# A change to a kernel

A Trainium2 kernel in Tile for eight cores. Each change is traced through the code before it is run; then its result is given, and at the end why.

## The inputs

From the reference program:

~~~python
kernel_name = 'mk_flamingo_gated_d1_seqx_r4_439fe1'
~~~

The reference program's inputs, by name, type and shape, before any split over the cores:

~~~text
x: bfloat16 [8, 256, 512]
ctx_2048: bfloat16 [8, 256, 512]
g_xattn: bfloat16 [1]
g_ffn: bfloat16 [1]
L0_xattn_Wq: bfloat16 [1024, 512]
L0_xattn_Wk: bfloat16 [512, 128]
L0_xattn_Wv: bfloat16 [512, 128]
L0_xattn_Wsk: bfloat16 [512, 128]
L0_xattn_Wsv: bfloat16 [512, 128]
L0_xattn_Wo: bfloat16 [512, 512]
L0_ffn_w_router: bfloat16 [512, 128]
L0_ffn_w_gate: bfloat16 [512, 2048]
L0_ffn_w_up: bfloat16 [512, 2048]
L0_ffn_w_down: bfloat16 [256, 512]
L0_ffn_amplitudes: bfloat16 [128, 8, 2]
L0_ffn_expert_scale: bfloat16 [128]
L0_ffn_shared_w_gate: bfloat16 [512, 512]
L0_ffn_shared_w_up: bfloat16 [512, 512]
L0_ffn_shared_w_down: bfloat16 [512, 512]
~~~

## The kernel

This version passes the check below.

~~~python
import numpy as np
import ml_dtypes
import concourse.bass as bass
import concourse.tile as tile
from concourse import mybir
BF = mybir.dt.bfloat16
F32 = mybir.dt.float32
ALU = mybir.AluOpType
ACTF = mybir.ActivationFunctionType
AX = mybir.AxisListType
P = 128
T = 256
HID = 512
NKV = 8
G = 4
D = 16
BIG = 1e30
QW = 512
KB = (slice(0, 4), slice(2, 8))
KW = (256, 384)
CORES = ("core_a", "core_b", "hbm")
def input_shard_spec():
    return {"x": (CORES, None, None), "ctx_2048": (CORES, None, None)}
def _bf(a):
    return np.asarray(a, np.float32).astype(ml_dtypes.bfloat16)
def _split(a):
    hi = _bf(a).astype(np.float32)
    lo = _bf(np.asarray(a, np.float64) - hi).astype(np.float32)
    return hi, lo
def _tables():
    q = np.arange(T)
    qb, qi = q // 32, q % 32
    slopes = 2.0 ** (-8.0 * np.arange(32) / 32)
    hi, lo = _split(slopes)
    se = hi + lo
    qa = np.zeros((16, NKV, 8, G, 32), np.float32)
    h = np.arange(32).reshape(NKV, 1, G, 1)
    pos = np.arange(T).reshape(1, 8, 1, 32) - 128.0
    qa[0] = np.broadcast_to(hi[h], qa[0].shape)
    qa[1] = np.broadcast_to(lo[h], qa[1].shape)
    sh, sl = _split(-se[h] * pos)
    qa[2], qa[3] = np.broadcast_to(sh, qa[0].shape), np.broadcast_to(sl, qa[0].shape)
    for b in range(8):
        qa[5 + b, :, b] = 1.0
    qm = np.zeros((3, 32, T), np.float32)
    r = np.arange(32)[:, None]
    for c in range(3):
        diag = (qb % 3 == c)[None, :] & (qi[None, :] < r)
        far = ((qb - 2) % 3 == c)[None, :] & (qi[None, :] >= r)
        qm[c] = diag | far
    k = np.arange(T)
    kb = k // 32
    ka = np.zeros((16, T), np.float32)
    ka[0] = ka[1] = k - 128.0
    ka[2] = ka[3] = 1.0
    ka[4] = 1.0
    for b in range(8):
        ka[5 + b] = np.where((b < kb) | (b > kb + 2), -BIG, 0.0)
    km = np.zeros((3, 32, T), np.float32)
    for c in range(3):
        km[c] = np.where((kb % 3 == c)[None, :] & ((k % 32)[None, :] == r), -BIG, 0.0)
    two = lambda a: np.repeat(a.reshape(-1, 8, 1, 32), 2, axis=2)
    rows = []
    for t in range(2):
        q_ = qa.reshape(16, NKV, 2, 4 * G * 32)[:, :, t]
        k_ = np.broadcast_to(two(ka)[:, KB[t]].reshape(16, 1, -1), (16, NKV, KW[t]))
        rows.append(_bf(np.concatenate([q_, k_], axis=2).reshape(16, -1)))
    return (
        *rows,
        _bf(np.concatenate([qm.reshape(96, T), two(km).reshape(96, 2 * T)], axis=1)),
        _bf(np.eye(P)),
    )
def kernel(tc: tile.TileContext, ins: dict, outs: list) -> None:
    nc = tc.nc
    r0_n, r1_n, m_n, id_n = _tables()
    r_d = [nc.inline_tensor(r0_n, name="tab_r0"), nc.inline_tensor(r1_n, name="tab_r1")]
    m_d = nc.inline_tensor(m_n, name="tab_m")
    id_d = nc.inline_tensor(id_n, name="tab_id")
    with (
        tc.sbuf_pool(name="const", bufs=1) as cp,
        tc.sbuf_pool(name="work", bufs=2) as wp,
        tc.psum_pool(name="big", bufs=2) as pb,
        tc.psum_pool(name="mid", bufs=4) as ps,
    ):
        every = cp.tile([P, 8, 2, HID], BF, name="every")
        with (
            tc.collective(replica_groups=[list(range(8))], shared_outs=[every[:]], sems=3) as cc,
            tc.manual_schedule(),
        ):
            _body(tc, ins, outs[0], cc, every, cp, wp, pb, ps, (r_d, m_d, id_d))
def _body(tc, ins, out, cc, every, cp, wp, pb, ps, tabs):
    nc = tc.nc
    r_d, m_d, id_d = tabs
    pc4 = lambda ap: ap.rearrange("(p c) n -> p c n", c=4)
    cp4 = lambda ap: ap.rearrange("(c p) n -> p c n", p=P)
    mhalf = cp.tile([P, 2], F32, name="mhalf")
    warm = cp.tile([P, 512], BF, name="warm")
    wtmp = cp.tile([P, 1], F32, name="wtmp")
    xin = cp.tile([P, 2, HID], BF, name="xin")
    cin = cp.tile([P, 2, HID], BF, name="cin")
    ident = cp.tile([P, P], BF, name="ident")
    wsk = cp.tile([P, 4, P], BF, name="wsk")
    wk = cp.tile([P, 4, P], BF, name="wk")
    wsv = cp.tile([P, 4, P], BF, name="wsv")
    wv = cp.tile([P, 4, P], BF, name="wv")
    wq = cp.tile([P, 8, HID], BF, name="wq")
    m_sb = cp.tile([P, 3 * T], BF, name="m_sb")
    qm_sb, km_sb = m_sb[:, 0:T], m_sb[:, T : 3 * T]
    QK = [cp.tile([P, NKV, QW + KW[t]], BF, name="QK%d" % t) for t in range(2)]
    qk = [cp.tile([P, QW + KW[t]], BF, name="qk%d" % t) for t in range(2)]
    wo = cp.tile([P, 4, HID], BF, name="wo")
    wr = cp.tile([P, 4, P], BF, name="wr")
    wg = cp.tile([P, 4, 2048], BF, name="wg")
    wu = cp.tile([P, 4, 2048], BF, name="wu")
    sg = cp.tile([P, 4, HID], BF, name="sg")
    su = cp.tile([P, 4, HID], BF, name="su")
    sd = cp.tile([P, 4, HID], BF, name="sd")
    wd = cp.tile([P, 2, HID], BF, name="wd")
    gx = cp.tile([P, 1], BF, name="gx")
    gf = cp.tile([P, 1], BF, name="gf")
    amp = cp.tile([P, 8, 2], BF, name="amp")
    esc = cp.tile([P, 1], BF, name="esc")
    PT = [cp.tile([P, NKV, G, w], BF, name="PT%d" % w) for w in (256, 384)]
    PT32 = [a[:].bitcast(F32) for a in PT]
    V = cp.tile([P, 4, NKV, D + 1], BF, name="V")
    rows_x = lambda name, t: ins[name][0, t * P : (t + 1) * P]
    put_r = lambda t: nc.sync.dma_start(out=QK[t][112:128].rearrange("p g n -> p (g n)"), in_=r_d[t][:, :])
    nc.sync.dma_start(out=xin[:, 0], in_=rows_x("x", 0))
    nc.sync.dma_start(out=ident[:], in_=id_d[:, :])
    nc.sync.dma_start(out=cin[:, 0], in_=rows_x("ctx_2048", 0))
    nc.sync.dma_start(out=xin[:, 1], in_=rows_x("x", 1))
    nc.sync.dma_start(out=wq[:, 0:4], in_=pc4(ins["L0_xattn_Wq"][0:HID]))
    nc.sync.dma_start(out=wq[:, 4:8], in_=pc4(ins["L0_xattn_Wq"][HID:]))
    nc.sync.dma_start(out=wsk[:], in_=pc4(ins["L0_xattn_Wsk"][:, :]))
    nc.sync.dma_start(out=wk[:], in_=pc4(ins["L0_xattn_Wk"][:, :]))
    nc.sync.dma_start(out=cin[:, 1], in_=rows_x("ctx_2048", 1))
    put_r(0)
    nc.sync.dma_start(out=wsv[:], in_=pc4(ins["L0_xattn_Wsv"][:, :]))
    nc.sync.dma_start(out=wv[:], in_=pc4(ins["L0_xattn_Wv"][:, :]))
    put_r(1)
    nc.sync.dma_start(out=gx[:], in_=ins["g_xattn"][:].unsqueeze(0).to_broadcast([P, 1]))
    nc.sync.dma_start(out=gf[:], in_=ins["g_ffn"][:].unsqueeze(0).to_broadcast([P, 1]))
    nc.sync.dma_start(out=amp[:], in_=ins["L0_ffn_amplitudes"][:, :, :])
    nc.sync.dma_start(out=esc[:], in_=ins["L0_ffn_expert_scale"][:].unsqueeze(1))
    nc.gpsimd.dma_start(out=m_sb[0:96], in_=m_d[:, :])
    nc.vector.memset(mhalf[:], -0.5)
    nc.vector.memset(warm[:], 0.0)
    nc.vector.memset(PT32[1][:, :, :, 64:96], 0.0)
    nc.vector.memset(PT32[1][:, :, :, 160:192], 0.0)
    nc.gpsimd.memset(V[:, :, :, D : D + 1], 1.0)
    nc.gpsimd.memset(PT32[0][:, :, :, 0:32], 0.0)
    nc.scalar.activation(wtmp[:], mhalf[:, 0:1], ACTF.Exp)
    def warm_pe(n):
        pw0 = ps.tile([P, 512], F32, name="mid")
        for i in range(n):
            nc.tensor.matmul(pw0[:], warm[:, 0:P], warm[:], start=True, stop=True)
    warm_pe(7)
    def ln_stats(src):
        mv = wp.tile([P, 2], F32, name="mv")
        rs = wp.tile([P, 1], F32, name="rs")
        sts = wp.tile([P, 6], F32, name="st")
        nc.vector.bn_stats(sts[:], src)
        nc.vector.bn_aggr(mv[:], sts[:])
        nc.vector.tensor_scalar(rs[:], mv[:, 1:2], 1e-5, None, ALU.add)
        nc.gpsimd.tensor_tensor(rs[:], rs[:], mhalf[:, 0:1], ALU.pow)
        return mv, rs
    def ln_apply(dst, src, mv, rs):
        nc.vector.tensor_scalar(dst, src, mv[:, 0:1], rs[:], ALU.subtract, ALU.mult)
    def transpose4(dst, src, eng, inter):
        pt = ps.tile([P, 4, P], BF, name="mid")
        v = src.rearrange("q (p c) -> q c p", c=4) if inter else src.rearrange("q (c p) -> q c p", c=4)
        for c in range(4):
            nc.tensor.transpose(pt[:, c], v[:, c], ident[:])
        copy = nc.scalar.copy if eng is nc.scalar else eng.tensor_copy
        src = pt[:] if len(dst.shape) == 3 else pt[:].rearrange("p c (b k) -> p c b k", k=32)
        copy(dst, src)
    actT = cp.tile([P, 8, 2 * T], BF, name="actT")
    for u in range(2):
        nc.gpsimd.memset(
            actT[:, 4 * u : 4 * u + 4].bitcast(F32).rearrange("p c (b s k) -> p c b s k", s=2, k=16)[:, :, :, 1 - u], 0.0
        )
    def act_blocks(c, s, t):
        return actT[:, c].rearrange("p c (b s k) -> p c b s k", s=2, k=32)[:, :, 4 * t : 4 * t + 4, s]
    xn = cp.tile([P, 2, HID], BF, name="xn")
    wqp = cp.tile([P, 8, G, P], BF, name="wqp")
    def permute_wq(c):
        nc.vector.tensor_copy(
            wqp[:, c].rearrange("p j (g d) -> p g j d", d=D),
            wq[:, c].rearrange("p (g j d) -> p g j d", g=NKV, j=G),
        )
    def consts(eng, t, g):
        copy = eng.copy if eng is nc.scalar else eng.tensor_copy
        copy(
            QK[t][0:96, g, 0:QW].rearrange("p (b j i) -> p b j i", j=G, i=32),
            qm_sb[0:96, t * P : (t + 1) * P].rearrange("p (b i) -> p b i", i=32).unsqueeze(2).to_broadcast([96, 4, G, 32]),
        )
        copy(QK[t][0:96, g, QW:], km_sb[0:96, 64 * KB[t].start : 64 * KB[t].stop])
    def put_qk(q, t, g):
        q.dma_start(out=QK[t][96:112, g], in_=qk[t][16 * g : 16 * g + 16])
    pqs = {}
    def proj_q(t, c):
        if c == 0:
            pqs[t] = [pb.tile([P, 2, 512], F32, name="big") for _ in range(2)]
        for j in range(G):
            nc.tensor.matmul(
                pqs[t][j // 2][:, j % 2, 0:P],
                wqp[:, c, j],
                act_blocks(slice(c, c + 1), c // 4, t)[:, 0],
                start=(c == 0),
                stop=(c == 7),
            )
    def evac_q(t):
        for h in range(2):
            dst = qk[t][:, 0:QW].rearrange("p (b j i) -> p j b i", j=G, i=32)[:, 2 * h : 2 * h + 2]
            src = pqs[t][h][:, :, 0:P].rearrange("p j (b i) -> p j b i", i=32)
            if h or t:
                nc.scalar.mul(dst, src, 0.25)
            else:
                nc.vector.tensor_scalar(dst, src, 0.25, None, ALU.mult)
    kps = {}
    def proj_k(s, w, t):
        pk = kps[s, t] = ps.tile([P, P], F32, name="mid")
        for c in range(4):
            nc.tensor.matmul(
                pk[:], w[:, c], act_blocks(slice(4 * s + c, 4 * s + c + 1), s, t)[:, 0], start=(c == 0), stop=(c == 3)
            )
    def evac_k(s, t, u):
        copy = nc.scalar.copy if s == 0 or t == 1 else nc.vector.tensor_copy
        dst = qk[u][:, QW:].rearrange("p (b s k) -> p b s k", s=2, k=32)[:, :, s]
        v = kps[s, t][:].rearrange("p (b k) -> p b k", k=32)
        if u == 0:
            copy(dst, v)
        elif t == 0:
            copy(dst[:, 0:2], v[:, 2:4])
        else:
            copy(dst[:, 2:6], v)
    ctx_c, x_c = slice(0, 4), slice(4, 8)
    lns = [ln_stats(xin[:, t]) for t in range(2)]
    transpose4(act_blocks(ctx_c, 0, 0), cin[:, 0], nc.scalar, True)
    for t in range(2):
        ln_apply(xn[:, t], xin[:, t], *lns[t])
    transpose4(act_blocks(x_c, 1, 0), xn[:, 0], nc.scalar, True)
    for c in range(8):
        permute_wq(c)
        proj_q(0, c)
    proj_k(0, wsk, 0)
    proj_k(1, wk, 0)
    for g in range(4, 8):
        consts(nc.gpsimd, 0, g)
    evac_q(0)
    evac_k(0, 0, 0)
    evac_k(1, 0, 0)
    for g in range(4):
        put_qk(nc.sync, 0, g)
        put_qk(nc.gpsimd, 0, g + 4)
    nc.sync.dma_start(out=wr[:], in_=pc4(ins["L0_ffn_w_router"][:, :]))
    for h in range(2):
        nc.sync.dma_start(out=wo[:, 2 * h : 2 * h + 2], in_=cp4(ins["L0_xattn_Wo"][256 * h : 256 * h + 256]))
    evac_k(0, 0, 1)
    consts(nc.vector, 0, 0)
    transpose4(act_blocks(ctx_c, 0, 1), cin[:, 1], nc.scalar, True)
    evac_k(1, 0, 1)
    proj_k(0, wsk, 1)
    consts(nc.vector, 0, 1)
    transpose4(act_blocks(x_c, 1, 1), xn[:, 1], nc.scalar, True)
    for c in range(4):
        proj_q(1, c)
    for g in range(2, 4):
        consts(nc.vector, 0, g)
    for g in range(6, 8):
        consts(nc.vector, 1, g)
    def proj_v(kb):
        pv = ps.tile([P, P], F32, name="mid")
        for c in range(8):
            nc.tensor.matmul(
                pv[:], actT[:, c, kb * P : (kb + 1) * P], (wsv, wv)[c // 4][:, c % 4], start=(c == 0), stop=(c == 7)
            )
        nc.scalar.copy(V[:, kb, :, 0:D], pv[:].rearrange("p (g d) -> p g d", d=D))
    loads = []
    def load_cols(dst, src, c0):
        for c in (c0, c0 + 256):
            loads.append((dst[:, :, c : c + 256], pc4(src[:, c : c + 256])))
    load_cols(wg, ins["L0_ffn_w_gate"], 0)
    load_cols(wu, ins["L0_ffn_w_up"], 0)
    for n in range(1, 4):
        load_cols(wg, ins["L0_ffn_w_gate"], 512 * n)
        load_cols(wu, ins["L0_ffn_w_up"], 512 * n)
    load_cols(sg, ins["L0_ffn_shared_w_gate"], 0)
    load_cols(su, ins["L0_ffn_shared_w_up"], 0)
    loads.append((wd[:], cp4(ins["L0_ffn_w_down"][:, :])))
    for h in range(2):
        loads.append((sd[:, 2 * h : 2 * h + 2], cp4(ins["L0_ffn_shared_w_down"][256 * h : 256 * h + 256])))
    def load(n=1):
        for _ in range(min(n, len(loads))):
            o, i_ = loads.pop(0)
            nc.gpsimd.dma_start(out=o, in_=i_)
    load(2)
    consts(nc.gpsimd, 1, 0)
    Mx = cp.tile([P, 2, NKV, 4], BF, name="Mx")
    def row_max(t, g, pr):
        w = 128 if t == 0 and pr == 0 else 192
        pt = pb.tile([P, 2, 512], F32, name="big") if t == 0 and 2 <= g < 6 and pr else ps.tile([P, 2, 256], F32, name="mid")
        for i in range(2):
            b = 2 * pr + i
            kb = max(0, 4 * t + b - 2) - KB[t].start
            nc.tensor.matmul(
                pt[:, i, 0:w],
                QK[t][:, g, b * P : (b + 1) * P],
                QK[t][:, g, QW + 64 * kb : QW + 64 * kb + w],
                start=True,
                stop=True,
            )
        nc.vector.tensor_reduce(Mx[:, t, g, 2 * pr : 2 * pr + 2], pt[:, :, 0:w], AX.X, ALU.max, negate=True)
    mTs = [cp.tile([8, P], BF, name="mT%d" % i) for i in range(4)]
    def put_max(t, gp):
        pm = ps.tile([8, P], BF, name="mid")
        nc.tensor.transpose(pm[:], Mx[:, t, 2 * gp : 2 * gp + 2].rearrange("p g b -> p (g b)"), ident[:])
        mT = mTs[gp]
        nc.scalar.copy(mT[:], pm[:])
        for u in range(2):
            nc.sync.dma_start(
                out=QK[t][116:117, 2 * gp + u, 0:QW].rearrange("p (b n) -> p b n", b=4), in_=mT[4 * u : 4 * u + 4]
            )
    def probs(t, g):
        pt = pb.tile([P, 1024], F32, name="big")
        v = pt[:, 512:].rearrange("p (j u n) -> p u j n", j=G, u=2)
        w = pt[:, 0:768].rearrange("p (u j n) -> p u j n", j=G, u=3)
        if t == 0:
            pieces = ((1, 2, 2, w[:, 0]), (0, 0, 2, w[:, 1]), (0, 2, 2, w[:, 2]))
        else:
            pieces = ((2, 0, 4, pt[:, 0:512].rearrange("p (j n) -> p j n", j=G)), (3, 2, 2, v[:, 0]), (1, 0, 2, v[:, 1]))
        for kb, b0, nb, o in pieces:
            nc.tensor.matmul(
                o.rearrange("p j (b i) -> p j b i", i=32),
                QK[t][:, g, QW + P * (kb - t) : QW + P * (kb - t + 1)],
                QK[t][:, g, b0 * P : (b0 + nb) * P].rearrange("p (b j i) -> p j b i", j=G, i=32),
                start=True,
                stop=True,
            )
        if t == 0:
            nc.scalar.activation(PT[0][:, g, :, 64:].rearrange("p j (u n) -> p u j n", u=3), w, ACTF.Exp)
        else:
            nc.scalar.activation(
                PT[1][:, g].rearrange("p j (u n) -> p u j n", u=2)[:, :, :, 0:P],
                pt[:].rearrange("p (u j n) -> p u j n", u=2, j=G),
                ACTF.Exp,
            )
    on = [cp.tile([P, 32, D], BF, name="on%d" % t) for t in range(2)]
    po = {}
    def pv_mm(t, g):
        slots = ((0, 128), (1, 0)) if t == 0 else ((1, 256), (2, 0), (3, 128))
        if g % 2 == 0:
            po[t] = ps.tile([P, 8, 17], F32, name="mid")
        for j in range(G):
            for i, (kb, s0) in enumerate(slots):
                nc.tensor.matmul(
                    po[t][:, (g % 2) * 4 + j],
                    PT[t][:, g, j, s0 : s0 + P],
                    V[:, kb, g],
                    start=(i == 0),
                    stop=(i == len(slots) - 1),
                )
        if g % 2:
            rc = wp.tile([P, 8, 1], F32, name="rc")
            nc.vector.reciprocal(rc[:], po[t][:, :, 16:17])
            u = g // 2
            nc.vector.tensor_tensor(
                on[t][:, 8 * u : 8 * u + 8], po[t][:, :, 0:16], rc[:].to_broadcast([P, 8, 16]), ALU.mult
            )
    tgx = cp.tile([P, 1], F32, name="tgx")
    tgf = cp.tile([P, 1], F32, name="tgf")
    mixs = cp.tile([P, 8], BF, name="mixs")
    x1 = [cp.tile([P, HID], F32, name="x1_%d" % t) for t in range(2)]
    xT = [cp.tile([P, 4, P], BF, name="xT%d" % t) for t in range(2)]
    oT = [actT[:, 4 * t : 4 * t + 4, 0:P] for t in range(2)]
    st = {}
    def post_a(t):
        transpose4(oT[t], on[t][:].rearrange("p h d -> p (h d)"), nc.vector if t == 0 else nc.scalar, False)
    def post_b(t):
        pw = ps.tile([P, HID], F32, name="mid")
        for c in range(4):
            nc.tensor.matmul(pw[:], oT[t][:, c], wo[:, c], start=(c == 0), stop=(c == 3))
        nc.vector.scalar_tensor_tensor(x1[t][:], pw[:], tgx[:], xin[:, t], ALU.mult, ALU.add)
        st[t] = ln_stats(x1[t][:])
    def post_c(t):
        ln_apply(xn[:, t], x1[t][:], *st[t])
    def post_d(t):
        transpose4(xT[t][:], xn[:, t], nc.vector if t == 0 else nc.scalar, True)
    dg = [cp.tile([P, 8, P], BF, name="dg%d" % t) for t in range(2)]
    rt = [{}, {}]
    def router_a(t):
        f = lambda n, w, d=F32: wp.tile([P, w], d, name=n)
        pl = ps.tile([P, P], F32, name="mid")
        for c in range(4):
            nc.tensor.matmul(pl[:], xT[t][:, c], wr[:, c], start=(c == 0), stop=(c == 3))
        r = rt[t]
        r.update(lg=f("lg", P), t8=f("t8", 8), nm=f("nm", 1), ex=f("ex", P), zs=f("zs", 1), e4=f("e4", 4), s4=f("s4", 1))
        nc.vector.tensor_copy(r["lg"][:], pl[:])
        nc.vector.max(r["t8"][:], r["lg"][:])
        nc.vector.tensor_scalar(r["nm"][:], r["t8"][:, 0:1], -1.0, None, ALU.mult)
        nc.scalar.activation(r["ex"][:], r["lg"][:], ACTF.Exp, bias=r["nm"][:], accum_out=r["zs"][:])
        nc.scalar.activation(r["e4"][:], r["t8"][:, 0:4], ACTF.Exp, bias=r["nm"][:], accum_out=r["s4"][:])
    def router_b(t):
        r = rt[t]
        lr = wp.tile([P, P], F32, name="lr")
        cf = wp.tile([P, P], BF, name="cf")
        rd = wp.tile([P, 1], F32, name="rd")
        nc.vector.memset(r["t8"][:, 4:8], 3e38)
        nc.vector.match_replace(lr[:], r["t8"][:], r["lg"][:], -3e38)
        nc.vector.tensor_tensor(lr[:], lr[:], r["lg"][:], ALU.not_equal)
        nc.vector.tensor_tensor(cf[:], lr[:], r["ex"][:], ALU.mult)
        nc.vector.scalar_tensor_tensor(rd[:], r["zs"][:], 1e-8, r["s4"][:], ALU.mult, ALU.add)
        nc.vector.reciprocal(rd[:], rd[:])
        r.update(cf=cf, rd=rd)
    def router_c(t):
        r = rt[t]
        pc = ps.tile([P, P], BF, name="mid")
        nc.tensor.transpose(pc[:], r["cf"][:], ident[:])
        cT = wp.tile([P, P], BF, name="cT")
        nc.scalar.copy(cT[:], pc[:])
        r.update(cT=cT)
    def router_d(t):
        r = rt[t]
        pk8 = ps.tile([P, 8], F32, name="mid")
        nc.tensor.matmul(pk8[:], r["cT"][:], mixs[:], start=True, stop=True)
        c8 = wp.tile([P, 8], F32, name="c8")
        nc.vector.tensor_scalar(c8[:], pk8[:], r["rd"][:], 1.0 if t else 0.5, ALU.mult, ALU.mult)
        for k in range(8):
            eng = nc.gpsimd if k >= (3 if t == 0 else 4) else nc.vector
            eng.tensor_scalar(dg[t][:, k], ident[:], c8[:, k : k + 1], None, ALU.mult)
    def mix_table():
        sq = cp.tile([P, 8, 2], F32, name="sq")
        p8 = cp.tile([P, 8], F32, name="p8")
        p1 = cp.tile([P, 1], F32, name="p1")
        nc.vector.tensor_tensor(sq[:], amp[:], amp[:], ALU.mult)
        nc.vector.tensor_tensor(p8[:], sq[:, :, 0], sq[:, :, 1], ALU.add)
        nc.vector.reduce_sum(p1[:], p8[:], axis=AX.X)
        nc.vector.tensor_scalar(p1[:], p1[:], 1e-8, None, ALU.add)
        nc.vector.reciprocal(p1[:], p1[:])
        nc.vector.tensor_tensor(p1[:], p1[:], esc[:], ALU.mult)
        nc.vector.tensor_scalar(mixs[:], p8[:], p1[:], None, ALU.mult)
    mine = cp.tile([P, 2, HID], BF, name="mine")
    bs = [wq[:, 4 * t : 4 * t + 4].rearrange("p c n -> p (c n)") for t in range(2)]
    sb = [cp.tile([P, 4, P], BF, name="sb%d" % t) for t in range(2)]
    mx = [cp.tile([P, 2, P], BF, name="mx%d" % t) for t in range(2)]
    def block(t, n, between=None):
        s = slice(512 * n, 512 * (n + 1))
        x = xT[t]
        pg = pb.tile([P, 2, 512], F32, name="big")
        for c in range(4):
            nc.tensor.matmul(pg[:, 0], x[:, c], wg[:, c, s], start=(c == 0), stop=(c == 3))
        for c in range(4):
            nc.tensor.matmul(pg[:, 1], x[:, c], wu[:, c, s], start=(c == 0), stop=(c == 3))
        if between:
            between()
        sl = wp.tile([P, 512], BF, name="sl")
        if t:
            nc.scalar.activation(sl[:], pg[:, 0], ACTF.Silu)
        else:
            nc.scalar.activation(sl[:], pg[:, 0], ACTF.Tanh, scale=0.5)
            up = wp.tile([P, 512], BF, name="up")
            nc.scalar.copy(up[:], pg[:, 1])
            nc.vector.scalar_tensor_tensor(sl[:], sl[:], 1.0, pg[:, 0], ALU.add, ALU.mult)
        nc.vector.tensor_tensor(bs[t][:, s], sl[:], pg[:, 1] if t else up[:], ALU.mult)
    def shared(t, hf):
        pg = ps.tile([P, 2, 256], F32, name="mid")
        for u, w in ((0, sg), (1, su)):
            for i in range(2):
                ii = 2 * hf + i
                for c in range(4):
                    nc.tensor.matmul(
                        pg[:, u, i * P : (i + 1) * P],
                        w[:, c, ii * P : (ii + 1) * P],
                        xT[t][:, c],
                        start=(c == 0),
                        stop=(c == 3),
                    )
        sl = wp.tile([P, 256], BF, name="sl2")
        dst = sb[t][:, 2 * hf : 2 * hf + 2].rearrange("p i q -> p (i q)")
        if t:
            nc.scalar.activation(sl[:], pg[:, 0], ACTF.Silu)
            nc.vector.tensor_tensor(dst, sl[:], pg[:, 1], ALU.mult)
        else:
            nc.scalar.activation(sl[:], pg[:, 0], ACTF.Tanh, scale=0.5)
            nc.vector.scalar_tensor_tensor(sl[:], sl[:], 1.0, pg[:, 0], ALU.add, ALU.mult)
            nc.vector.scalar_tensor_tensor(dst, sl[:], 0.5, pg[:, 1], ALU.mult, ALU.mult)
    def mix(t):
        pm = ps.tile([P, 2, P], F32, name="mid")
        for ih in range(2):
            for k in range(8):
                nc.tensor.matmul(
                    pm[:, ih],
                    bs[t][:, k * 256 + ih * P : k * 256 + (ih + 1) * P],
                    dg[t][:, k],
                    start=(k == 0),
                    stop=(k == 7),
                )
        (nc.scalar.copy if t else nc.vector.tensor_copy)(mx[t][:], pm[:])
    def down(t, cols):
        w = cols.stop - cols.start
        pd = ps.tile([P, w], F32, name="mid")
        for i in range(4):
            nc.tensor.matmul(pd[:], sb[t][:, i], sd[:, i, cols], start=(i == 0), stop=False)
        for i in range(2):
            nc.tensor.matmul(pd[:], mx[t][:, i], wd[:, i, cols], start=False, stop=(i == 1))
        nc.vector.scalar_tensor_tensor(mine[:, t, cols], pd[:], tgf[:], x1[t][:, cols], ALU.mult, ALU.add)
    def send(sem, t, cols):
        return cc.remote_dma_broadcast_einops(
            every[:, :, t, cols], mine[:, t, cols], remote_sem=cc.sems[sem], repeat="R p f -> S p R f"
        )
    def store(sem, inc, t, cols):
        cc.wait_inc(cc.sems[sem], inc, acquire=[every[:, :, t, cols]])
        nc.sync.dma_start(
            out=out[:, t * P : (t + 1) * P, cols].rearrange("r p f -> p r f"), in_=every[:, :, t, cols]
        )
    ITEMS = [(t, gp) for t in range(2) for gp in range(4)]
    LAG = 3
    for s in range(8 + LAG + 1):
        rm = [(ITEMS[s][0], 2 * ITEMS[s][1] + g, p) for g in range(2) for p in range(2)] if s < 8 else []
        pr = [(ITEMS[s - LAG][0], 2 * ITEMS[s - LAG][1] + g) for g in range(2)] if 0 <= s - LAG < 8 else []
        pv = [(ITEMS[s - LAG - 1][0], 2 * ITEMS[s - LAG - 1][1] + g) for g in range(2)] if s > LAG else []
        for a in rm[0:2]:
            row_max(*a)
        if s == 0:
            proj_k(1, wk, 1)
            evac_k(0, 1, 1)
            evac_k(1, 1, 1)
        if 1 <= s < 8:
            put_max(*ITEMS[s - 1])
        for h in range(2):
            if pr:
                probs(*pr[h])
            if s == LAG + 5 and h == 0:
                put_max(*ITEMS[7])
                post_a(0)
            if s == LAG + 6 and h == 0:
                post_b(0)
            if s == LAG + 7 and h == 1:
                post_d(0)
            if pv and s >= 8:
                pv_mm(*pv[h])
            if s == LAG + 5 and h == 0:
                mix_table()
                for o, i_ in loads:
                    nc.sync.dma_start(out=o, in_=i_)
            if s == LAG + 8 and h == 0:
                router_a(0)
            if rm:
                row_max(*rm[2 + h])
            if s == 0:
                proj_q(1, 4 + 2 * h)
                proj_q(1, 5 + 2 * h)
            if s in (1, 4):
                proj_v((s - 1) // 3 * 2 + h)
        if s == 0:
            evac_q(1)
            for g in range(0, 8, 2):
                put_qk(nc.gpsimd, 1, g)
                put_qk(nc.gpsimd, 1, g + 1)
                if g:
                    load()
                if g < 4:
                    consts(nc.gpsimd, 1, g // 2 + 1)
            for g in range(3, 6):
                consts(nc.gpsimd, 1, g)
                load()
            load(len(loads) - 3)
        if s == LAG + 3:
            nc.scalar.activation(tgx[:], gx[:], ACTF.Tanh)
            nc.scalar.activation(tgf[:], gf[:], ACTF.Tanh)
        if pv and s < 8:
            pv_mm(*pv[0])
            pv_mm(*pv[1])
        if s == LAG + 6:
            post_c(0)
    full = slice(0, HID)
    lo, hi = slice(0, HID // 2), slice(HID // 2, HID)
    router_b(0)
    block(0, 0)
    post_a(1)
    block(0, 1)
    router_c(0)
    post_b(1)
    post_c(1)
    block(0, 2)
    router_d(0)
    block(0, 3)
    shared(0, 0)
    post_d(1)
    shared(0, 1)
    router_a(1)
    router_b(1)
    block(1, 0, lambda: mix(0))
    down(0, full)
    inc0 = send(0, 0, full)
    router_c(1)
    block(1, 1)
    router_d(1)
    block(1, 2)
    store(0, inc0, 0, full)
    block(1, 3)
    shared(1, 0)
    shared(1, 1)
    mix(1)
    down(1, lo)
    inc1 = send(1, 1, lo)
    down(1, hi)
    inc2 = send(2, 1, hi)
    store(1, inc1, 1, lo)
    store(2, inc2, 1, hi)
~~~

## The check

Each version is built for the chip and then run in the instruction-level simulator with its race detector on. The run must end, and the outputs must be finite and agree with the reference within bounds. A version can fail by a data race, a semaphore race, a deadlock, NaN or inf, wrong values, a read of memory that it has not written, or a refusal by the build. The simulator fills memory that was never written with NaN and refuses most reads of bytes that still belong to an earlier tile. Tile gives a tile its slot at its first write; tiles of one tag take their slots in the order in which the code first writes them, while other ready work may be reordered; a deadlock over slots is found when the kernel is built. The race detector takes semaphore waits and drains, with what follows from them, as order. Queue order serves between TensorE's matmuls and transposes, except in the row-tile case below; on another engine it does not order a compute instruction's write after an earlier compute instruction's read, whatever the distance. It also counts as data races, when nothing orders them, two engines on one PSUM bank and 32-partition quadrant, reads included; two matmuls from different row tiles of one tiling mode into one bank and quadrant; and two Pool instructions in which different Q7 cores both read or both write the same 16 partitions, the cores being counted from each operand's start partition. A wait on an engine's compute instruction covers its earlier compute instructions. Most reads of SBUF or PSUM bytes last written under another tensor's name are refused, padding included.

## Change 1, to the kernel above

~~~diff
--- before.py
+++ after.py
@@ -361,11 +361,12 @@
                     stop=(i == len(slots) - 1),
                 )
         if g % 2:
-            rc = wp.tile([P, 8, 1], F32, name="rc")
-            nc.vector.reciprocal(rc[:], po[t][:, :, 16:17])
             u = g // 2
             nc.vector.tensor_tensor(
-                on[t][:, 8 * u : 8 * u + 8], po[t][:, :, 0:16], rc[:].to_broadcast([P, 8, 16]), ALU.mult
+                on[t][:, 8 * u : 8 * u + 8],
+                po[t][:, :, 0:16],
+                po[t][:, :, 16:17].to_broadcast([P, 8, 16]),
+                ALU.divide,
             )
     tgx = cp.tile([P, 1], F32, name="tgx")
     tgf = cp.tile([P, 1], F32, name="tgf")
@@ -519,58 +520,59 @@
         rm = [(ITEMS[s][0], 2 * ITEMS[s][1] + g, p) for g in range(2) for p in range(2)] if s < 8 else []
         pr = [(ITEMS[s - LAG][0], 2 * ITEMS[s - LAG][1] + g) for g in range(2)] if 0 <= s - LAG < 8 else []
         pv = [(ITEMS[s - LAG - 1][0], 2 * ITEMS[s - LAG - 1][1] + g) for g in range(2)] if s > LAG else []
-        for a in rm[0:2]:
-            row_max(*a)
-        if s == 0:
-            proj_k(1, wk, 1)
-            evac_k(0, 1, 1)
-            evac_k(1, 1, 1)
-        if 1 <= s < 8:
-            put_max(*ITEMS[s - 1])
-        for h in range(2):
-            if pr:
-                probs(*pr[h])
-            if s == LAG + 5 and h == 0:
-                put_max(*ITEMS[7])
-                post_a(0)
-            if s == LAG + 6 and h == 0:
-                post_b(0)
-            if s == LAG + 7 and h == 1:
-                post_d(0)
-            if pv and s >= 8:
+        if s < 8:
+            row_max(*rm[0])
+            if pv:
+                pv_mm(*pv[0])
+            if s == 0:
+                proj_k(1, wk, 1)
+                evac_k(0, 1, 1)
+                evac_k(1, 1, 1)
+            else:
+                put_max(*ITEMS[s - 1])
+            row_max(*rm[1])
+            for h in range(2):
+                if pr:
+                    probs(*pr[h])
+                if s == 0:
+                    proj_q(1, 4 + 2 * h)
+                    proj_q(1, 5 + 2 * h)
+                if s in (1, 4):
+                    proj_v((s - 1) // 3 * 2 + h)
+                row_max(*rm[2 + h])
+                if s in (1, 2):
+                    put_qk(nc.sync, 1, 2 * s - 2 + h)
+            if pv:
+                pv_mm(*pv[1])
+        else:
+            for h in range(2):
+                if pr:
+                    probs(*pr[h])
+                if s == LAG + 5 and h == 0:
+                    put_max(*ITEMS[7])
+                    post_a(0)
+                if s == LAG + 6 and h == 0:
+                    post_b(0)
+                if s == LAG + 7 and h == 1:
+                    post_d(0)
                 pv_mm(*pv[h])
-            if s == LAG + 5 and h == 0:
-                mix_table()
-                for o, i_ in loads:
-                    nc.sync.dma_start(out=o, in_=i_)
-            if s == LAG + 8 and h == 0:
-                router_a(0)
-            if rm:
-                row_max(*rm[2 + h])
-            if s == 0:
-                proj_q(1, 4 + 2 * h)
-                proj_q(1, 5 + 2 * h)
-            if s in (1, 4):
-                proj_v((s - 1) // 3 * 2 + h)
+                if s == LAG + 5 and h == 0:
+                    mix_table()
+                    for o, i_ in loads:
+                        nc.sync.dma_start(out=o, in_=i_)
+                if s == LAG + 8 and h == 0:
+                    router_a(0)
         if s == 0:
             evac_q(1)
-            for g in range(0, 8, 2):
+            for g in range(4, 8):
                 put_qk(nc.gpsimd, 1, g)
-                put_qk(nc.gpsimd, 1, g + 1)
-                if g:
-                    load()
-                if g < 4:
-                    consts(nc.gpsimd, 1, g // 2 + 1)
-            for g in range(3, 6):
+            for g in range(1, 6):
                 consts(nc.gpsimd, 1, g)
                 load()
             load(len(loads) - 3)
         if s == LAG + 3:
             nc.scalar.activation(tgx[:], gx[:], ACTF.Tanh)
             nc.scalar.activation(tgf[:], gf[:], ACTF.Tanh)
-        if pv and s < 8:
-            pv_mm(*pv[0])
-            pv_mm(*pv[1])
         if s == LAG + 6:
             post_c(0)
     full = slice(0, HID)
~~~

### Trace

1. Hunks in order.
 - `pv_mm`: removes the `rc` tile (work pool) and `nc.vector.reciprocal`. The normalisation becomes one `nc.vector.tensor_tensor` with `ALU.divide`, reading `po[t][:, :, 0:16]` and `po[t][:, :, 16:17].to_broadcast([P, 8, 16])`.
 - Main loop, `s < 8`: `pv_mm(*pv[0])` moves after `row_max(*rm[0])`, `pv_mm(*pv[1])` to the end of the branch. `proj_k`/`evac_k` or `put_max` stand between `rm[0]` and `rm[1]`. Tags `mid` and `big` are concerned.
 - `put_qk(nc.sync, 1, 2 * s - 2 + h)` is added at s = 1, 2.
 - `s >= 8`: the old statements, in an `else`.
 - `s == 0` tail: `put_qk(nc.gpsimd, 1, g)` for g = 4..7, `consts` for g = 1..5 with one `load()` each.
 - The old trailing `pv_mm` pair goes.

2. The operands of the divide. `po[t] = ps.tile([P, 8, 17], F32, name="mid")` comes from `tc.psum_pool(name="mid", bufs=4)`. Therefore the first tensor input is in PSUM, and the second, column 16 of the same tile, is in PSUM too. Can VectorE take both? The Trainium skill's PSUM page says that a VectorE instruction may take at most one tensor input from PSUM, and that with two the chip reads the second as zeros and reports no error. Its exceptions are pointer scalars and the two match-instruction pairs.
 Is the second input a pointer scalar? That is a `[P, 1]` operand. Here it is `[P, 8, 16]` with a zero step in the last dimension and eight different values per partition, passed as the second tensor of `tensor_tensor`. It is a tensor input, so neither exception covers it. The old code had `rc` in SBUF as the second input, which kept the rule. This is a real break of an operand rule.

3. Does any earlier code already use two PSUM tensors in one VectorE instruction? `block` for t = 0 computes `sl` from `sl` (SBUF) and `pg[:, 0]`, then multiplies by `up`, copied to SBUF. `shared` pairs `sl` with `pg[:, 1]`. `post_b` pairs `pw` with `xin`. `down` pairs `pd` with `x1`. Each has one PSUM input. Nothing in the passing code shows that the form is accepted.

4. When is the divide met? `pv` is non-empty for s > 3, that is s = 4..11, and `g % 2` is true for the second item of each. So eight divides exist: `(0,1)` at s = 4 up to `(1,7)` at s = 11. They are always traced, whatever the input data. If the operand rule is enforced when the instruction is built, it stops the build. If a run were to follow the chip's reading of zeros, the quotient would be a nonzero sum over zero, giving inf in `on[0]`.

5. The rest of the divide. Output `on[t][:, 8*u : 8*u + 8]` is BF16 in SBUF, shape `[P, 8, 16]`; both inputs are that shape. Columns 0..16 of all eight blocks are written by the two `pv_mm` calls: `(g % 2) * 4 + j` gives 0..3 then 4..7. The matmul writes 17 columns because `V[:, kb, g]` has D + 1. The values exist, so only the operand's memory is at fault.

6. Slots of `mid` at s = 4. Does holding `po[0]` across the trip starve the pool? Order: `rm[0]` (t = 1, so `mid`), `po[0]` from `pv_mm(0,0)`, `pm` of `put_max(0,3)`, `rm[1]`, `proj_v(2)`, `rm[2]`, `proj_v(3)`, `rm[3]`, then `pv_mm(0,1)`. `po[0]` holds one of four slots; each other tile is read and released by an instruction written right beside it: `tensor_reduce`, `nc.scalar.copy(mT[:], pm[:])`, or the copy into `V`. Slots come from a free pool, so three remain in rotation. Trips 5..7 lack `proj_v` and are lighter. No cycle appears.

7. Slots at s = 0. `kps[0, 1]` is written before the loop and read by `evac_k(0, 1, 1)`. New order: `rm[0]`, `proj_k(1, wk, 1)`, both evacuations, `rm[1]`. At most `kps[0,1]`, `rm[0]` and `kps[1,1]` are live: three of four. For `big`, both slots are held by `pqs[1]` until `evac_q(1)` at the end of s = 0; `row_max` uses `big` only for t = 0 and 2 ≤ g < 6 with `pr`, first at s = 1 (`rm[1]` = (0,2,1)). This closes at the `g` test.

8. Moved reads by `pv_mm`. At s = 4 it reads `PT[0][:, 0..1]`, written by `probs` at s = 3, and `V` blocks 0 and 1, written by `proj_v` at s = 1. At s = 8 it reads t = 1, `V` blocks 1, 2, 3; blocks 2, 3 were written at s = 4. All are written in earlier trips.

9. `put_qk` for t = 1. s = 1 gives g = 0, 1; s = 2 gives g = 2, 3; gpsimd covers 4..7. All eight are covered once. The source `qk[1]` is complete after `evac_q(1)` at s = 0 and the `evac_k(.., 1)` calls. The first reader of `QK[1]` is `row_max` at s = 4. Partitions 96..111 do not meet row 116 of `put_max`.

10. `consts` and loads. For t = 1: g = 0 before the loop, 1..5 here, 6 and 7 on VectorE; complete. `loads` has 4 + 12 + 4 + 1 + 2 = 23 entries; `load(2)` leaves 21, five more leave 16, `load(13)` leaves 3, issued on sync at s = 8. `wd` and both halves of `sd` are thereby loaded before `down`.

11. The `else` branch. s = 8..11 always has `pv`, so the dropped `if pv` is harmless; s = 11 has empty `pr`, still guarded. `put_max(*ITEMS[7])` stays at s = 8, `probs` of that item starts at s = 10.

12. Weighing. The rescheduling closes on every point traced. The divide with two PSUM tensor inputs is certain on every schedule. It is an operand that the hardware rules disallow, knowable from the instruction alone, so refusal at build is the likeliest first failure. If it is not refused, a zero divisor giving inf is next; a simulator that reads both inputs would let it pass. The printed lines do not show which check catches it. The forecast is a refusal by the build.

Verdict before the run: the build refuses it (chance of passing: 10 in 100).

### Result

The version was refused by the build.

~~~text
AssertionError: tensor_tensor: in0 and in1 cannot both be in PSUM; an instruction reads at most one non-scalar input from PSUM (copy one to SBUF first)
~~~

## Trying a fix

Step 2 found this fault: the message's `in0` is `po[t][:, :, 0:16]` and its `in1` is the broadcast `po[t][:, :, 16:17]`, both in PSUM. The repair must put the eight denominators in SBUF and keep `ALU.divide`. No other printed instruction pairs two PSUM inputs.

~~~diff
--- before.py
+++ after.py
@@ -362,9 +362,11 @@
                 )
         if g % 2:
+            rc = wp.tile([P, 8, 1], F32, name="rc")
+            nc.vector.tensor_copy(rc[:], po[t][:, :, 16:17])
             u = g // 2
             nc.vector.tensor_tensor(
                 on[t][:, 8 * u : 8 * u + 8],
                 po[t][:, :, 0:16],
-                po[t][:, :, 16:17].to_broadcast([P, 8, 16]),
+                rc[:].to_broadcast([P, 8, 16]),
                 ALU.divide,
             )
~~~

The divide then has one PSUM input and one SBUF input, the same placement as the multiply of the passing kernel, and `rc` takes back only its former space. Two risks remain. The refused build may have hidden an objection to `ALU.divide` itself, and `po[0]` now holds a `mid` slot across several tiles of a trip. Three slots stay free and each tile between has its own release, so a pass is likely. Chance of passing: 85 in 100.

The patched version stopped with an error in the simulator.

~~~text
concourse.bass_interp.WorkerFailure: Worker process crashed during simulation: 1 (exit code 1), 2 (exit code 1), 3 (exit code 1), 4 (exit code 1), 5 (exit code 1), 6 (exit code 1), 7 (exit code 1), 8 (exit code 1)
Worker 1 raised NotImplementedError: DVE TensorTensor wait:S[DVE_88]>=56 out=[dt.bfloat16@on0_342_set:[[512, 128], [1, 128]]] in=[dt.float32@mid_532_set:[[136, 128], [17, 8], [1, 16]], dt.float32@rc_596_set:[[8, 128], [1, 8], [0, 16]]] op=AluOpType.divide  update:S[DVE_88]++1 layer=timed_kernel: divide has no VectorE implementation on trn2 (neuron-cc rejects it); use GpSimd
(The other workers' errors are in this exception's `raised`, and on stderr.)
~~~

### A second try, on top of the first

The first fault is gone: the message lists `mid_532_set` and `rc_596_set` as inputs, and the build no longer refuses them. Another fault that it hid now shows. All eight workers crash; worker 1 names a DVE TensorTensor with `op=AluOpType.divide`, which has no VectorE implementation on trn2. The change set this off by turning `ALU.mult` into `ALU.divide`; the first patch kept that operator. The message offers GpSimd, but that engine cannot read `po[t]` in PSUM. The repair must normalise with supported operations: `nc.vector.reciprocal` writes `rc` in SBUF, and `ALU.mult` applies it. Only these operator lines are at fault, so the new order of the loop stays. No other printed line uses `ALU.divide`.

~~~diff
--- before.py
+++ after.py
@@ -363,5 +363,5 @@
         if g % 2:
             rc = wp.tile([P, 8, 1], F32, name="rc")
-            nc.vector.tensor_copy(rc[:], po[t][:, :, 16:17])
+            nc.vector.reciprocal(rc[:], po[t][:, :, 16:17])
             u = g // 2
             nc.vector.tensor_tensor(
@@ -369,5 +369,5 @@
                 po[t][:, :, 0:16],
                 rc[:].to_broadcast([P, 8, 16]),
-                ALU.divide,
+                ALU.mult,
             )
     tgx = cp.tile([P, 1], F32, name="tgx")
~~~

The two instructions are now those of the passing kernel, with one PSUM input each, so both the operand rule and the missing operator are settled. The build has already accepted the new order and its slots, and the copy becomes a reciprocal without changing any tile. What remains is a race or wrong value in the moved `pv_mm` and `put_qk` calls, which the crash may have hidden; their producers all stand in earlier trips, so a pass is likely. Chance of passing: 92 in 100.

The patched version passed the check.

The pass confirms that `nc.vector.reciprocal` with `ALU.mult` cures both faults for the check, and that the new order of `pv_mm` and `put_qk` holds in it; the patched version was not run on a chip. No order is added beyond the passing kernel's own read of `rc`. What is given up is the single-instruction divide, while the whole rescheduling stays. No other printed place needs mending.

## Why change 1 failed

Two rules decide the case. A VectorE instruction may take at most one tensor input from PSUM, as the build and the Trainium skill's PSUM page say. The broadcast view holds eight values per partition, so it is not a `[P, 1]` pointer scalar. The second rule is on the operator: by the simulator's message, VectorE has no divide on trn2, whatever memory the inputs are in. The refusal at build hid it, and it showed once the denominators were in SBUF.

Before the change both rules were kept. `nc.vector.reciprocal` read the denominators from PSUM as its one tensor input and wrote `rc` in SBUF, and the multiply took one input from each memory.

On a chip. The build refuses this version, so no program exists and nothing reaches a chip.

The trace in hindsight. The forecast of a refusal by the build was right. Step 2 decided it: it placed both operands in the `mid` PSUM tile and ruled out the pointer-scalar exception.

Step 3 is false where it says "Each has one PSUM input": in `block` for t = 0 the final multiply takes `sl` and `up`, both in SBUF, so it has none. Its conclusion stands, since no listed call has two.

Step 5 is false where it says "only the operand's memory is at fault": the operator is a second fault. For the same reason step 12 is wrong in both of its forecasts for a version that is not refused, that "a zero divisor giving inf is next" and that "a simulator that reads both inputs would let it pass"; the first try's run stopped on the divide with its operands' memory already mended. The trace asked about the operands' memory, shapes and values, and never whether VectorE can divide.

Recounts agree: eight divides over s = 4 to 11, 23 loads falling to 21, 16 and 3, and three of four `mid` slots at s = 0.

The patched version keeps the new order whole, so its pass settles the slot and ordering doubts of steps 6 to 11 for this check.

To carry over. When a change gives a VectorE instruction new operands or a new operator, as in folding a reciprocal and a multiply into one `tensor_tensor`, check two things. At most one tensor input may be in PSUM, and a broadcast view with several values per partition still counts as a tensor. The engine must also have the operator: VectorE has no divide on trn2, and a refusal over the operands can hide that.
